# A change to a kernel

A Trainium2 kernel in raw Bass. Each change is traced through the code before it is run; then its result is given, and at the end why.

## The inputs

From the reference program:

~~~python
kernel_name = 'mk_gps_d1_gnn_r8_e88e23'
~~~

The reference program's inputs, by name, type and shape:

~~~text
x: float32 [6250, 256]
src: int32 [100000]
dst: int32 [100000]
L0_gnn_W1: float32 [256, 256]
L0_gnn_att_src1: float32 [4, 64]
L0_gnn_att_dst1: float32 [4, 64]
L0_gnn_b1: float32 [256]
L0_gnn_W2: float32 [256, 256]
L0_gnn_att_src2: float32 [4, 64]
L0_gnn_att_dst2: float32 [4, 64]
L0_gnn_b2: float32 [256]
L0_mix_Wqkv: float32 [1536, 256]
L0_mix_Wout: float32 [256, 512]
L0_mix_bout: float32 [256]
L0_ffn_gate_w: float32 [256, 16]
L0_ffn_gate_b: float32 [16]
L0_ffn_w1: float32 [16, 256, 512]
L0_ffn_b1: float32 [16, 512]
L0_ffn_w2: float32 [16, 512, 256]
L0_ffn_b2: float32 [16, 256]
L0_ffn_gamma: float32 [256]
L0_ffn_beta: float32 [256]
~~~

## The kernel

This version passes the check below. Parts that the changes do not touch are left out, as marked.

~~~python
from contextlib import ExitStack
import numpy as np
import concourse.bass as bass
from concourse import mybir
F32 = mybir.dt.float32
BF16 = mybir.dt.bfloat16
I32 = mybir.dt.int32
U32 = mybir.dt.uint32
ALU = mybir.AluOpType
ACT = mybir.ActivationFunctionType
AX = mybir.AxisListType
ds = bass.ds
P = 128
N = 6250
E = 100000
C = 256
H = 4
CH = C // H
NT = (N + P - 1) // P
# ... lines 20 to 27 left out
GW = C + H
# ... lines 29 to 37 left out
NX = 16
# ... lines 39 to 82 left out
    skewed(eng, NT, BUFS, BUFS, 1, [(o, told(step)) for o, step in stages])
# ... lines 84 to 87 left out
def build(nc, a, out):
# ... lines 89 to 95 left out
    xf_d = scratch("xf_d", ((NT + 1) * P, GW))
    moe_d = scratch("moe_d", ((NT + 1) * P, C))
    spare_d = scratch("spare_d", (2, P, P))
    weights_in = nc.alloc_semaphore(name="weights_in")
    with ExitStack() as top:
# ... lines 101 to 119 left out
        w1 = sb("w1", [P, NX, 2, FF])
        acc = sb("acc", [P, NT + 3, GW])
        extra = acc[:, NT, 0:4 * (NT + 1)].rearrange("p (t c) -> p t c", c=4)
        with ExitStack() as gnn:
            identb = sb("identb", [P, P], BF16, gnn)
            iota = sb("iota", [P, P], BF16, gnn)
            mixM = sb("mixM", [P, 2, C], F32, gnn)
# ... lines 127 to 132 left out
            attention = (xnT_d, eps, wkvT, wq, woutT, zmix, sq, ks, vs, xnT, dotsT, mixM)
# ... lines 134 to 152 left out
            combine = (a, xnT_d, xf_d, moe_d, ident, ones, eps, mixM, hot, extra, w1, weights_in, ahead)
# ... lines 154 to 160 left out
        with ExitStack() as ffn:
            w2 = sb("w2", [P, NX, FF // P, C], F32, ffn)
            b1T = sb("b1T", [P, NX, FF // P], F32, ffn)
            stage(order, a, xf_d, ident, ones, hot, extra, token, expert_f, expert, landed, acc, w1, w1e, w2, b1T, weights_in)
            stage(experts, a, xf_d, moe_d, spare_d, ident, expert, expert_f, token, landed, w1, w1e, w2, b1T, acc, weights_in)
        stage(finish, a, moe_d, out, eps, ident, acc)
    nc.clear_and_free_semaphores([weights_in])
def prepare_edges(nc, a, srcp, ident, identb, ones, iota, eps, code, lower, upper, first_tile, passes, sem):
    with ExitStack() as ctx:
# ... lines 170 to 182 left out
        rows = sb("rows", [1, 2 * P])
# ... lines 184 to 195 left out
        s = {n: sem("e_" + n) for n in ("filled", "loaded", "stored", "consts", "steps", "turned", "rowed", "spread", "tiled", "zeroed")}
# ... lines 197 to 200 left out
        def _(sp):
            sp.dma_start(srcp[0:E].rearrange("(p f) -> p f", p=P // 4), a["src"].rearrange("(p f) -> p f", p=P // 4)).then_inc(s["stored"], 16)
            sp.wait_ge(s["filled"], 3)
            sp.dma_start(srcp[E:NC * CE].rearrange("(p t) -> p t", t=KT), zero_i[0:P - REST, :]).then_inc(s["stored"], 16)
# ... lines 205 to 208 left out
            sp.wait_ge(s["stored"], 32)
# ... lines 210 to 220 left out
        def _(dve):
# ... lines 222 to 239 left out
            dve.wait_ge(s["turned"], 1)
            chain.link(dve.tensor_copy(rows[:], ps[0:1, 0:2 * P]))
            chain.link(dve.tensor_copy(rows_i[:], rows[:, 0:P]))
            chain.link(dve.tensor_scalar(start_i[:], rows_i[:], P - 1, None, ALU.bitwise_and))
            chain.link(dve.tensor_copy(spread_row[:, 0, :], rows[:, 0:NC]))
            dve.tensor_copy(spread_row[:, 1, :], start_i[:, 0:NC]).then_inc(s["rowed"], 1)
            chain.link(dve.tensor_scalar(first_tile[:], rows_i[:, 0:NC], 7, None, ALU.arith_shift_right))
            chain.link(dve.tensor_tensor(span[:], rows[:, P:2 * P], rows[:, 0:P], ALU.subtract))
# ... lines 248 to 254 left out
            chain.link(dve.tensor_tensor(due[:, 0:NC], rows[:, 0:NC], due[:, 0:NC], ALU.subtract))
# ... lines 256 to 272 left out
        def _(pe):
# ... lines 274 to 276 left out
            pe.transpose(ps[0:1, P:2 * P], ends[:, 1:2], ident[:]).then_inc(s["turned"], 1)
            pe.wait_ge(s["rowed"], 1)
            pe.matmul(ps2[:, 0:2 * NC], ones[0:1, :], spread_row[:].rearrange("o a k -> o (a k)"), start=True, stop=True).then_inc(s["spread"], 1)
def project_inputs(nc, a, xnT_d, table, ident, eps, acc, dtab, dotsT, wkvT, wq, woutT, wext1, sem):
    with ExitStack() as ctx:
# ... lines 282 to 301 left out
        loaded, steps, turned, moved = sem("i_loaded"), sem("i_steps"), sem("i_turned"), sem("i_moved")
# ... lines 303 to 316 left out
        def _(dve):
# ... lines 318 to 325 left out
            for g in range(6):
                dve.wait_ge(turned, g + 1)
# ... lines 328 to 339 left out
        def _(pe):
            pe.wait_ge(loaded, 144)
            for g in range(6):
# ... lines 343 to 350 left out
                ins.then_inc(turned, 1)
        first_block.close()
        s = {n: sem("i_" + n) for n in ("x_in0", "x_in1", "x_in2", "x_in3", "xT_out0", "xT_out1", "xT_out2", "xT_out3", "xT_ps", "xT", "h_ps", "h_out",
                                        "h_stored", "stats", "root", "xn", "first", "norm", "tick")}
        block2 = ctx.enter_context(nc.Block())
        @block2.sync
        def _(sp):
            def load(i, q):
# ... lines 359 to 362 left out
            tiles(sp, (0, load))
# ... lines 364 to 371 left out
        def _(dve):
            first, norm = Chain(dve, s["first"]), Chain(dve, s["norm"])
            def stats(i, q):
# ... lines 375 to 377 left out
                dve.bn_aggr(mv[:, q % 2, :], st[:, q % 2, :]).then_inc(s["stats"], 1)
            def normalise(i, q):
                norm.at(i)
                dve.wait_ge(s["root"], i + 1)
# ... lines 382 to 385 left out
            tiles(dve, (1, normalise), (0, stats))
        @block2.scalar
        def _(act):
            def project(i, q):
# ... lines 390 to 392 left out
            def root(i, q):
                act.wait_ge(s["stats"], i + 1)
                act.activation(rs[:, q % 2, 0:1], mv[:, q % 2, 1:2], ACT.Sqrt, bias=eps[:, 0:1]).then_inc(s["root"], 1)
            def turned(i, q):
# ... lines 397 to 403 left out
            tiles(act, (0, root), (1, turned), (1, store_x), (2, project))
# ... lines 405 to 407 left out
        def _(pe):
            def project(i, q):
# ... lines 410 to 415 left out
            def turn(i, q):
# ... lines 417 to 422 left out
            tiles(pe, (1, turn), (2, project))
# ... lines 424 to 434 left out
def bounds(nc, layer, ident, ones, acc, dtab, own, peak, parts, wide, sem):
    with ExitStack() as ctx:
# ... lines 437 to 447 left out
        s = {n: sem(f"bd{layer}_{n}") for n in ("steps", "ends", "turned", "diagonal", "spread")}
        block = ctx.enter_context(nc.Block())
        @block.vector
        def _(dve):
# ... lines 452 to 458 left out
            dve.wait_ge(s["turned"], 1)
# ... lines 460 to 474 left out
        def _(pe):
            pe.wait_ge(s["ends"], 1)
            pe.transpose(ps[0:2 * H, 0:P], ends[:], ident[:]).then_inc(s["turned"], 1)
# ... lines 478 to 482 left out
def maxima(nc, layer, srcp, table, ident, identb, iota, own, peak, parts, wide, windows, sem):
    with ExitStack() as ctx:
# ... lines 485 to 508 left out
        s = {n: sem(f"m{layer}_{n}") for n in ("idx_in", "dwin", "g_in", "pass", "hot", "turned", "hotT", "targets", "placed", "placedT",
                                               "read", "steps", "ends", "tick")}
        block = ctx.enter_context(nc.Block())
        def passes_over(eng, begin, step, end=None):
            rounds = eng.value_load(passes[0:1, 0:1], min_val=1, max_val=NT + 1)
            with eng.Fori(0, rounds) as r:
# ... lines 515 to 538 left out
        def _(dve):
            chain = Chain(dve, s["steps"])
            STEPS = 10
            def step(g, c):
# ... lines 543 to 549 left out
                dve.wait_ge(s["targets"], g + 1)
# ... lines 551 to 586 left out
        def _(act):
            def step(g, c):
                act.wait_ge(s["turned"], g + 1)
# ... lines 590 to 593 left out
        def _(pe):
            def step(g, c):
# ... lines 596 to 598 left out
                ins.then_inc(s["turned"], 1)
# ... lines 600 to 603 left out
                ins.then_inc(s["targets"], 1)
# ... lines 605 to 611 left out
def gat_edges(nc, layer, srcp, table, identb, iota, acc, own, peak, parts, windows, attention, last, sem):
    with ExitStack() as ctx:
# ... lines 614 to 634 left out
        if attention:
            xnT_d, eps, wkvT, wq, woutT, zmix, sq, ks, vs, xnT, dotsT, mixM = attention
            a, table_out, ident, dtab, wext, scratch = last
# ... lines 638 to 646 left out
        else:
            a, xnT_d, xf_d, moe_d, ident, ones, eps, mixM, pair_hot, extra, w1, weights_in, scratch = last
# ... lines 649 to 659 left out
            hidden, xf, xfT, beta, gate = part(C), part(C), part(C), part(C), part(2 * NX).rearrange("p (k e) -> p k e", k=2)
# ... lines 661 to 671 left out
        names = ["idx_in0", "idx_in1", "idx_in2", "idx_in3", "g_in0", "g_in1", "g_in2", "g_in3", "hot", "turned", "hotT", "hotf", "targets", "dwin", "own", "own_weights",
                 "own_terms", "target_read", "logits", "weights", "scaled", "added", "acc", "pass", "dests", "dest_steps", "vsteps", "logit_steps", "tick",
                 "nears", "constants", "rden", "hidden", "fin_turned", "end"]
        if attention:
            names += ["xn_in0", "xn_in1", "keys_ps", "values_ps", "squared", "kvsum", "kvroot", "ks", "vs", "dots", "key",
                      "relu", "projected", "out", "stored"]
        else:
            names += ["x_in0", "x_in1", "mixed", "halves", "moments", "yb", "root", "inverse", "scale", "xf", "stored", "xfT", "gated",
# ... lines 680 to 684 left out
        def chunks(eng, begin, end, *stages):
            rounds = eng.value_load(passes[0:1, 0:1], min_val=1, max_val=NT + 1)
            with eng.Fori(0, rounds) as r:
                def told(step):
                    return lambda c, k, u: step(r * NC + c, c, k, k % 2, r * len(range(k, NC, SLOTS)) + u)
                def tile_of(step):
                    def even(c, k, u):
                        if k % 2 == 0:
                            b = k // 2
                            step(r * NT + (u * TURN + b), u * TURN + b, b, r * len(range(b, NT, TURN)) + u)
                    return even
                begin(r)
                skewed(eng, NC, SLOTS, 2, 2, [(o, tile_of(step) if by_tile else told(step)) for o, step, *by_tile in stages])
                end(r)
            return rounds
        def nothing(r):
            pass
        def new_pass(eng):
            return lambda r: hold(eng, s["pass"], r * 2 + 2, s["tick"])
        def new_dest(eng):
            return lambda r: hold(eng, s["dests"], r + 1, s["tick"])
        def both_new(eng):
            def begin(r):
                new_pass(eng)(r)
                new_dest(eng)(r)
            return begin
        def dest_of(eng, i):
            return eng.value_load(dest[0:1, ds(i, 1)], min_val=0, max_val=NT + 2)
        @block.sync
        def _(sp):
            def load(g, c, q, par, use):
                sp.wait_ge(s["logits"], g + 1)
                sp.dma_start(idx[:, q, :], srcp[ds(c * CE, CE)].rearrange("(p t) -> p t", t=KT)).then_inc(s[f"idx_in{q}"], 16)
            sp.sem_inc(s["stored"], PER_STORE)
            if attention:
                for kc in range(2):
                    sp.dma_start(bias[:, kc:kc + 1], a["L0_gnn_b1"][kc * P:(kc + 1) * P].rearrange("(p o) -> p o", o=1)).then_inc(s["constants"], 16)
                def load_x(t, i, b, use):
# ... lines 723 to 752 stand in the diff
            steps = Chain(pool, s["dest_steps"])
            def dests():
                pool.tensor_scalar(dest[:], iota[0:1, 0:NT], behind[:, 0:1], float(NT + 2), ALU.add, ALU.min).then_inc(s["dests"], 1)
            def gather(g, c, q, par, use):
                pool.wait_ge(s[f"idx_in{q}"], 16 * use + 16)
                hold(pool, s["added"], g + 1, s["tick"])
                for k in range(KT):
                    pool.indirect_dma_start(out=G[:, q, k, :], out_offset=None, in_=table,
                                            in_offset=bass.IndirectOffsetOnAxis(ap=idx[:, q, k:k + 1], axis=0)).then_inc(s[f"g_in{q}"], 16)
            def next_dests(r):
                hold(pool, s["stored"], r * (PER_STORE * NT) + PER_STORE * (NT + 1), s["tick"])
                pool.tensor_scalar(behind[:], behind[:], -SPREAD, None, ALU.add).then_inc(s["dest_steps"], 1)
                hold(pool, s["dest_steps"], r + 2, s["tick"])
                dests()
            if not attention:
                pool.iota(number_i[:], pattern=[[1, NX]], base=0, channel_multiplier=0).then_inc(s["number"], 1)
            steps.link(pool.tensor_scalar(behind[:], passes[:], -1.0, SPREAD, ALU.add, ALU.mult))
            dests()
            chunks(pool, nothing, next_dests, (0, gather))
        @block.vector
        def _(dve):
            dve.sem_inc(s["logits"], SLOTS)
            dve.sem_inc(s["target_read"], 1)
            dve.sem_inc(s["acc"], 4)
            dve.tensor_copy(code_r[:], code[:]).then_inc(s["pass"], 1)
            dve.tensor_copy(window_tile[:], first_tile[:]).then_inc(s["pass"], 1)
            dve.tensor_tensor(own[:], own[:], peak[:], ALU.subtract).then_inc(s["own"], 1)
            dve.wait_ge(s["own_weights"], 1)
            for h in range(H):
                f = acc[:, 0:NT, h * CH:(h + 1) * CH]
                dve.tensor_tensor(f, f, acc[:, 0:NT, C + h:C + h + 1].to_broadcast([P, NT, CH]), ALU.mult).then_inc(s["own_terms"], 1)
            dve.wait_ge(s["own_terms"], H)
            chain, nears = Chain(dve, s["vsteps"]), Chain(dve, s["nears"])
            nears.link(dve.tensor_scalar(closing[:], passes[:], -SPREAD, NT + 2 * SPREAD, ALU.mult, ALU.add))
            STEPS = 1
            logit = Chain(dve, s["logit_steps"])
            target, maximum = (both[:].rearrange("p (k g) h -> p k g h", g=2)[:, :, g, :] for g in range(2))
            def one_hot(g, c, q, par, use):
                for k in range(KT):
                    dve.tensor_scalar(hot[:, par, k, :], iota[:], code_r[:, ds(c * KT + k, 1)], None, ALU.is_equal).then_inc(s["hot"], 1)
# ... lines 793 to 799 stand in the diff
                dve.wait_ge(s["target_read"], g + 2)
                dve.wait_ge(s[f"g_in{q}"], 16 * KT * use + 16 * KT)
# ... lines 802 to 807 stand in the diff
                dve.tensor_tensor(f, f, w, ALU.mult).then_inc(s["scaled"], 1)
            def gain(g, c, q, par, use):
                first = dve.value_load(window_tile[0:1, ds(c, 1)], min_val=0, max_val=NT)
                dve.wait_ge(s["added"], g + 1 + SLOTS)
                for half_of, mask in enumerate((lower, upper)):
                    dve.wait_ge(s["acc"], g * 2 + 4)
                    into = acc[:, ds(first + half_of, 1), :].rearrange("p o f -> p (o f)")
                    dve.scalar_tensor_tensor(into, psA[:, par, 0:GW], mask[:, ds(c, 1)], into, ALU.mult, ALU.add).then_inc(s["acc"], 1)
            def denominators(t, i, b, use):
                dve.wait_ge(s["hidden"], t + 1)
                if attention:
                    dve.wait_ge(s["out"], t * 2 + 2)
                hold(dve, s["acc"], t * 4 + (8 if isinstance(i, int) and i == NT - 1 else 10), s["tick"])
                d = dest_of(dve, i)
                dve.reciprocal(rden[:], acc[:, ds(d, 1), C:GW].rearrange("p o h -> p (o h)")).then_inc(s["rden"], 1)
            def next_pass(r):
                dve.wait_ge(s["acc"], r * (2 * NC) + 2 * NC + 4)
                dve.tensor_scalar(code_r[:], code_r[:], -SPREAD, None, ALU.add).then_inc(s["pass"], 1)
                nears.at(r * 3 + 1)
                nears.link(dve.tensor_scalar(window_tile[:], window_tile[:], 1.0, closing[:, 0:1], ALU.add, ALU.max))
                nears.link(dve.tensor_scalar(closing[:], closing[:], SPREAD, None, ALU.add))
                nears.link(dve.tensor_scalar(window_tile[:], window_tile[:], NT, None, ALU.min))
                dve.sem_inc(s["pass"], 1)
            if attention:
                def sums(t, i, b, use):
                    dve.wait_ge(s["squared"], t + 1)
                    dve.tensor_reduce(ss[:, 0, :], sq.rearrange("p a (g d) -> p (a g) d", d=MD), AX.X, ALU.add).then_inc(s["kvsum"], 1)
                def keys(t, i, b, use):
                    key.at(t * 2)
                    dve.wait_ge(s["kvroot"], t + 1)
                    key.link(dve.reciprocal(ss[:, 2, :], ss[:, 1, :]))
                    key.link(dve.tensor_tensor(rkv[:], ss[:, 2, 0:MH], ss[:, 2, MH:2 * MH], ALU.mult))
                    dve.wait_ge(s["dots"], t + TURN)
                    dve.tensor_tensor(ks.rearrange("p (g d) -> p g d", d=MD), psKV[:, 0, :].rearrange("p (g d) -> p g d", d=MD),
                                      rkv[:].rearrange("p (g d) -> p g d", d=1).to_broadcast([P, MH, MD]), ALU.mult).then_inc(s["ks"], 1)
# ... lines 843 to 849 stand in the diff
                        dve.tensor_scalar(dotsT[h * MD:(h + 1) * MD, hp, h * MD:(h + 1) * MD], psM[h * MD:(h + 1) * MD, hp * P + h * MD:hp * P + (h + 1) * MD],
                                          1.0 / N, None, ALU.mult).then_inc(s["end"], 1)
                dve.wait_ge(s["end"], 9)
                dve.tensor_copy(zmix.rearrange("p k f -> p (k f)"), psKV[:].rearrange("p a f -> p (a f)")).then_inc(s["end"], 1)
                dve.wait_ge(s["end"], 11)
                dve.tensor_copy(mixM[:].rearrange("p k f -> p (k f)"), psM[:, 0:2 * C])
            else:
                steps = Chain(dve, s["end"])
                def stats(t, i, b, use):
                    hold(dve, s["mixed"], t + 1 + TURN, s["tick"])
                    dve.bn_stats(st, psY[:, 0:C]).then_inc(s["halves"], 1)
                    hold(dve, s["halves"], t + 1, s["tick"])
                    dve.bn_aggr(mv, st).then_inc(s["moments"], 1)
                def with_beta(t, i, b, use):
                    d = dest_of(dve, i)
                    dve.wait_ge(s["yb"], t + 1)
                    dve.tensor_tensor(acc[:, ds(d, 1), 0:C].rearrange("p o f -> p (o f)"), psY[:, 0:C], beta, ALU.add).then_inc(s["yb"], 1)
                def scales(t, i, b, use):
                    dve.wait_ge(s["root"], t + 1)
                    dve.reciprocal(rs[:, 1:2], rs[:, 0:1]).then_inc(s["inverse"], 1)
                    dve.wait_ge(s["inverse"], t + 1)
# ... lines 871 to 880 stand in the diff
                for k in range(2):
                    l = masked if k else logits
                    h = pair_hot[:, :, k, :]
                    steps.link(dve.tensor_reduce(top[:, :, k], l, AX.X, ALU.max))
                    steps.link(dve.tensor_tensor(h, l, top[:, :, k:k + 1].to_broadcast([P, NT, NX]), ALU.not_equal))
                    steps.link(dve.scalar_tensor_tensor(h, h, float(NX), wide, ALU.mult, ALU.add))
                    steps.link(dve.tensor_reduce(which[:, :, k], h, AX.X, ALU.min))
                    steps.link(dve.tensor_tensor(h, wide, which[:, :, k:k + 1].to_broadcast([P, NT, NX]), ALU.is_equal))
                    if k == 0:
                        steps.link(dve.scalar_tensor_tensor(masked, h, -3e38, logits, ALU.mult, ALU.add))
                dve.tensor_tensor(gap[:], top[:, :, 1], top[:, :, 0], ALU.subtract).then_inc(s["gap"], 1)
                dve.wait_ge(s["exp"], 1)
                steps.link(dve.tensor_scalar(one[:], gap[:], 1.0, None, ALU.add))
                steps.link(dve.reciprocal(one[:], one[:]))
                steps.link(dve.tensor_tensor(extra[:, 0:NT, 0], one[:], gap[:], ALU.mult))
                dve.tensor_tensor(extra[:, 0:NT, 1], one[:], extra[:, 0:NT, 0], ALU.subtract)
                dve.tensor_copy(extra[:, 0:NT, 2], which[:, :, 0])
                dve.memset(extra[:, 0:NT, 3], 0.0)
                dve.memset(extra[:, NT, :], 0.0)
        @block.scalar
        def _(act):
            act.sem_inc(s["hotT"], 1)
            act.sem_inc(s["hidden"], 1)
            act.wait_ge(s["own"], 1)
            act.activation(acc[:, 0:NT, C:GW], own[:, 0:NT, :], ACT.Exp).then_inc(s["own_weights"], 1)
            def floats(g, c, q, par, use):
                act.wait_ge(s["hot"], g * KT + KT)
                act.wait_ge(s["added"], g + 1)
                act.activation(hotf[:, q, :, :], hot[:, par, :, :], ACT.Copy).then_inc(s["hotf"], 1)
            def turned(g, c, q, par, use):
                act.wait_ge(s["turned"], g + 1)
                act.activation(hotT[:, par, :, :], psT[:], ACT.Copy).then_inc(s["hotT"], 1)
            def exps(g, c, q, par, use):
                act.wait_ge(s["logits"], g + 1 + SLOTS)
                act.activation(G[:, q, :, C:GW], t[:], ACT.Exp).then_inc(s["weights"], 1)
                act.activation(psW[:, 0:KT * H].rearrange("p (k h) -> p k h", h=H), t[:], ACT.Exp).then_inc(s["weights"], 1)
            def divide(t, i, b, use):
                d = dest_of(act, i)
                act.wait_ge(s["rden"], t + 1)
                if not attention:
                    act.wait_ge(s["yb"], t + 1)
                act.wait_ge(s["fin_turned" if attention else "mixed"], t + (1 if attention else TURN))
                for h in range(H):
                    ins = act.activation(hidden[:, h * CH:(h + 1) * CH], acc[:, ds(d, 1), h * CH:(h + 1) * CH].rearrange("p o f -> p (o f)"), ACT.Copy, scale=rden[:, h:h + 1])
                ins.then_inc(s["hidden"], 1)
            if attention:
                def squares(t, i, b, use):
                    act.wait_ge(s["keys_ps"], t + 1 + TURN)
                    act.wait_ge(s["values_ps"], t + 1 + TURN)
                    act.wait_ge(s["kvsum"], t + 1)
                    act.activation(sq, psKV[:], ACT.Square).then_inc(s["squared"], 1)
                    act.wait_ge(s["dots"], t + 1)
                    act.activation(vs[b], psKV[:, 1, :], ACT.Copy).then_inc(s["vs"], 1)
                def roots(t, i, b, use):
                    act.wait_ge(s["kvsum"], t + 2)
                    act.activation(ss[:, 1, :], ss[:, 0, :], ACT.Sqrt, bias=eps[:, 0:1], scale=1.0 / MD).then_inc(s["kvroot"], 1)
                def relu(t, i, b, use):
                    act.wait_ge(s["fin_turned"], t + 2)
                    act.wait_ge(s["projected"], t + 1)
                    for kc in range(2):
                        ins = act.activation(hidT[:, kc, :], psF[:, kc * P:(kc + 1) * P], ACT.Relu, bias=bias[:, kc:kc + 1])
                    ins.then_inc(s["relu"], 1)
                def copies(t, i, b, use):
                    d = dest_of(act, i)
                    act.wait_ge(s["projected"], t + 2)
                    act.wait_ge(s["stored"], t * 16 + 16)
# ... lines 947 to 956 stand in the diff
                def root(t, i, b, use):
                    act.wait_ge(s["moments"], t + 1)
                    act.activation(rs[:, 0:1], mv[:, 1:2], ACT.Sqrt, bias=eps[:, 0:1]).then_inc(s["root"], 1)
                def normalise(t, i, b, use):
                    act.wait_ge(s["scale"], t + 1)
                    act.wait_ge(s["fin_turned"], t + 1)
                    act.wait_ge(s["stored"], t * 32 + 32)
                    act.activation(xf, psY[:, 0:C], ACT.Identity, bias=rs[:, 2:3], scale=rs[:, 1:2]).then_inc(s["xf"], 1)
                def xf_turned(t, i, b, use):
                    act.wait_ge(s["fin_turned"], t + 2)
                    act.wait_ge(s["gated"], t + 1)
                    act.activation(xfT, psX[:, 0:2 * P], ACT.Copy).then_inc(s["xfT"], 1)
# ... lines 969 to 978 stand in the diff
        def _(pe):
            pe.sem_inc(s["added"], SLOTS)
            pe.sem_inc(s["fin_turned"], 1)
            def targets(g, c, q, par, use):
                pe.wait_ge(s["dwin"], g + 1)
                pe.wait_ge(s["hotT"], g + 2)
                pe.wait_ge(s["target_read"], g + 1)
                if attention and later(c, 1):
                    pe.wait_ge(s["scaled"], g)
                for k in range(KT):
                    ins = pe.matmul(psD[:, 2 * k:2 * k + 2, :, :].rearrange("p g c h -> p (g c h)"), hotT[:, par, k, :], dwin[:, par, :], start=True, stop=True)
                ins.then_inc(s["targets"], 1)
            def turn(g, c, q, par, use):
                pe.wait_ge(s["hot"], g * KT + KT)
                pe.wait_ge(s["hotT"], g + 1)
                for k in range(KT):
                    ins = pe.transpose(psT[:, k, :], hot[:, par, k, :], identb[:])
                ins.then_inc(s["turned"], 1)
            def add(g, c, q, par, use):
                pe.wait_ge(s["hotf"], g + 1)
                pe.wait_ge(s["scaled"], g + 1)
                pe.wait_ge(s["acc"], g * 2 + 2)
                for k in range(KT):
                    ins = pe.matmul(psA[:, par, 0:GW], hotf[:, q, k, :], G[:, q, k, :], start=(k == 0), stop=(k == KT - 1))
                ins.then_inc(s["added"], 1)
            if attention:
                def values(t, i, b, use):
                    pe.wait_ge(s[f"xn_in{b}"], 16 * use + 16)
                    pe.wait_ge(s["vs"], t + 1)
                    for kc in range(2):
                        ins = pe.matmul(psKV[:, 1, :], xnT[b][:, kc * P:(kc + 1) * P], wkvT[:, kc, 1, :], start=(kc == 0), stop=(kc == 1))
                    ins.then_inc(s["values_ps"], 1)
                def keys(t, i, b, use):
                    pe.wait_ge(s["ks"], t + 1)
                    for kc in range(2):
                        ins = pe.matmul(psKV[:, 0, :], xnT[b][:, kc * P:(kc + 1) * P], wkvT[:, kc, 0, :], start=(kc == 0), stop=(kc == 1))
                    ins.then_inc(s["keys_ps"], 1)
                def dots(t, i, b, use):
                    pe.wait_ge(s["ks"], t + 2)
                    pe.wait_ge(s["vs"], t + 2)
                    r = rows_of(i)
                    for hp in range(4):
                        ins = pe.matmul(psM[:, hp * P:(hp + 1) * P], vs[b][0:r, hp * P:(hp + 1) * P], ks[0:r, hp * P:(hp + 1) * P],
                                        start=(not later(i, 1) and hp == 0), stop=(r == LAST), skip_group_check=True)
                    ins.then_inc(s["dots"], 1)
                def fin_turn(t, i, b, use):
                    pe.wait_ge(s["hidden"], t + 2)
                    pe.wait_ge(s["out"], t * 2 + 4)
                    for kc in range(2):
                        ins = pe.transpose(psF[:, kc * P:(kc + 1) * P], hidden[:, kc * P:(kc + 1) * P], ident[:])
                    ins.then_inc(s["fin_turned"], 1)
                def project(t, i, b, use):
                    pe.wait_ge(s["relu"], t + 1)
                    for kc in range(2):
                        ins = pe.matmul(psF[:, 0:HW], hidT[:, kc, :], wext[:, kc, :], start=(kc == 0), stop=(kc == 1))
                    ins.then_inc(s["projected"], 1)
                pe.sem_inc(s["dots"], TURN)
# ... lines 1036 to 1042 stand in the diff
                ins.then_inc(s["end"], 1)
                pe.wait_ge(s["end"], 10)
                for kc in range(2):
                    for hp in range(4):
                        ins = pe.matmul(psM[:, kc * C:(kc + 1) * C], wq[:, hp, kc * P:(kc + 1) * P], zmix[:, hp, :], start=(hp == 0), stop=(hp == 3))
                ins.then_inc(s["end"], 1)
            else:
                def mix(t, i, b, use):
                    pe.wait_ge(s[f"x_in{b}"], 32 * use + 32)
                    pe.wait_ge(s["hidden"], t + 2)
                    pe.wait_ge(s["xf"], t + 1)
                    for kc in range(2):
                        pe.matmul(psY[:, 0:C], xnT[b][:, kc * P:(kc + 1) * P], mixM[:, kc, :], start=(kc == 0), stop=False)
                    pe.matmul(psY[:, 0:C], ident[:], x[b], start=False, stop=False)
                    pe.matmul(psY[:, 0:C], ones[0:1, :], bias[0:1, 0:C], start=False, stop=False)
                    pe.matmul(psY[:, 0:C], ident[:], hidden, start=False, stop=True).then_inc(s["mixed"], 1)
                def fin_turn(t, i, b, use):
                    pe.wait_ge(s["xf"], t + 2)
                    pe.wait_ge(s["xfT"], t + 1)
                    for kc in range(2):
                        ins = pe.transpose(psX[:, kc * P:(kc + 1) * P], xf[:, kc * P:(kc + 1) * P], ident[:])
                    ins.then_inc(s["fin_turned"], 1)
                def gates(t, i, b, use):
                    pe.wait_ge(s["xfT"], t + 2)
                    pe.wait_ge(s["gate_logits"], t + 1)
                    for kc in range(2):
                        ins = pe.matmul(psG[:, 0:NX], xfT[:, kc * P:(kc + 1) * P], gate[:, kc, :], start=(kc == 0), stop=(kc == 1))
# ... lines 1070 to 1078 stand in the diff
            return ctx.enter_context(nc.sbuf_tensor(name, shape, dt))
        GROUP = 3
        groups = [range(g, min(g + GROUP, NT)) for g in range(0, NT, GROUP)]
        rest = w1e[:].rearrange("p a k f -> p (a k f)")[:, NT * 2 * NX:]
        b1, across, before, number = rest[0:NX * FF // P, 0:P], rest[:, P:2 * P], rest[:, 2 * P:3 * P], rest[:, 3 * P:3 * P + NT]
        work = sb("order_work", [P, 4 * NT * NX])
        size = NT * NX
        rank, both = (work[:, o:o + size].rearrange("p (t e) -> p t e", e=NX) for o in (0, 3 * size))
        total, carry = (work[:, o:o + size].rearrange("p (e t) -> p e t", t=NT) for o in (size, 2 * size))
        picked = both
        slots = work[:, 0:4 * GROUP * P].rearrange("p (b m f) -> p b m f", b=2, f=P)
        places = work[:, 4 * GROUP * P:4 * GROUP * (P + XT)].rearrange("p (b m f) -> p b m f", b=2, f=XT)
        none, found = work[:, 0:XT], work[:, XT:2 * XT]
        prev = sb("xprev", [P, NX])
        count = sb("xcount", [P, NX])
        count_i = sb("xcount_i", [P, NX], I32)
        ntiles = sb("ntiles", [P, NX])
        upto = sb("upto", [P, NX])
        columns = sb("xcolumns", [NX, 2])
        before_i = sb("xbefore_i", [1, XT], I32)
        earlier, idle = acc[0:1, NT + 1, 0:XT], acc[0:1, NT + 1, XT:2 * XT]
        past = sb("past", [NX, XT])
        first = sb("xfirst", [P, NX])
        row = work[:, size:size + 2 * NT].rearrange("p (t k) -> p t k", k=2)
        row_i = sb("row_i", [P, NT, 2], I32)
        part_i = sb("part_i", [P, NT, 2], I32)
        listed = 4 * GROUP * (P + XT)
        slot, tile = (work[:, listed + 2 * NT * k:listed + 2 * NT * (k + 1)].rearrange("p (t k) -> p t k", k=2) for k in range(2))
        number_i = sb("onumber_i", [P, NT], I32)
        across_i = sb("across_i", [P, P], I32)
        spare = sb("ospare", [P, 1])
        ps = [ctx.enter_context(nc.psum_tensor(f"ops{n}", [P, 512], F32)) for n in range(4)]
        psL = ctx.enter_context(nc.psum_tensor("opsL", [P, 512], F32))
        psB = ctx.enter_context(nc.psum_tensor("opsB", [P, 512], F32))
        psE = ctx.enter_context(nc.psum_tensor("opsE", [P, 512], F32))
        s = {n: sem("o_" + n) for n in ("consts", "steps", "both", "ranked", "pads", "slots", "places", "tokens", "listed", "b1", "b1T", "extra",
                                        "upto", "column", "past", "owner")}
        block = ctx.enter_context(nc.Block())
# ... lines 1117 to 1119 left out
        def _(sp):
            sp.dma_start(xf_d.rearrange("(t p) c -> p t c", p=P)[:, :, C:GW], extra).then_inc(s["extra"], 16)
# ... lines 1122 to 1235 left out
def experts(nc, a, xf_d, moe_d, spare_d, ident, expert, expert_f, token, landed, w1, w1e, w2, b1T, acc, weights_in, sem):
    with ExitStack() as ctx:
# ... lines 1238 to 1251 left out
        s = {n: sem("x_" + n) for n in ("x0", "x1", "x2", "x3", "turned", "xT", "w1e", "hid_ps", "hidT", "o_ps", "o", "b2_0", "b2_1", "scaled", "summed0", "summed1", "source", "target", "share", "tick")}
# ... lines 1253 to 1268 left out
        def _(act):
            def turned(j, q):
                act.wait_ge(s["turned"], j + 1)
# ... lines 1272 to 1285 left out
            pairs(act, (0, weights), (0, turned), (3, scale))
        @block.vector
        def _(dve):
# ... lines 1289 to 1294 left out
            def relu(j, q):
# ... lines 1296 to 1302 left out
            def number(j, q):
                if later(j, BUFS):
                    hold(dve, s["turned"], j - BUFS + 1, s["tick"])
# ... lines 1306 to 1317 left out
            pairs(dve, (0, number), (6, number_again), (6, result), (3, shares), (4, relu))
        @block.tensor
        def _(pe):
            def turn(j, q):
# ... lines 1322 to 1326 left out
                ins.then_inc(s["turned"], 1)
# ... lines 1328 to 1346 left out
            pairs(pe, (0, turn), (3, down), (1, up))
        @block.gpsimd
        def _(pool):
            def gather(j, q):
                hold(pool, s["source"], j + 1, s["tick"])
                pool.indirect_dma_start(out=x[:, q, :], out_offset=None, in_=xf_d,
                                        in_offset=bass.IndirectOffsetOnAxis(ap=source[:, q:q + 1], axis=0)).then_inc(s[f"x{q}"], 16)
            def add(j, q):
# ... lines 1355 to 1359 left out
                pool.indirect_dma_start(out=moe_d, out_offset=bass.IndirectOffsetOnAxis(ap=target[:, q % 2:q % 2 + 1], axis=0),
# ... lines 1361 to 1366 left out
def finish(nc, a, moe_d, out, eps, ident, acc, sem):
    with ExitStack() as ctx:
# ... lines 1369 to 1380 left out
        s = {n: sem("f_" + n) for n in ("loaded", "halves", "stats", "root", "reciprocal", "centred", "inverse", "summed", "o", "tick")}
# ... lines 1382 to 1388 left out
        def _(sp):
            sp.dma_start(gamma[:], a["L0_ffn_gamma"].rearrange("(o e) -> o e", o=1).to_broadcast([P, C])).then_inc(s["loaded"], 16)
            def load(i, q):
                if later(i, DEEP):
                    sp.wait_ge(s["centred"], i - DEEP + 1)
                sp.dma_start(moe[:, q, :], moe_d[ds(i * P, P), :]).then_inc(s[f"moe{q}"], 16)
            deep(sp, (0, load))
        @block.gpsimd
        def _(pool):
            def store(i, q):
                r = rows_of(i)
                pool.wait_ge(s["o"], i + 1)
                pool.dma_start(out[ds(i * P, r), :], o[0:r, q, :]).then_inc(s[f"out{q}"], 16)
            deep(pool, (0, store))
# ... lines 1403 to 1405 left out
        def _(act):
            def root(i, q):
                act.wait_ge(s["stats"], i + 1)
                act.activation(rs[:, q % BUFS, 0:1], mv[:, q % BUFS, 1:2], ACT.Sqrt, bias=eps[:, 0:1]).then_inc(s["root"], 1)
# ... lines 1410 to 1419 left out
            deep(act, (4, copy), (1, root), (2, invert))
        @block.vector
        def _(dve):
            def stats(i, q):
                dve.wait_ge(s[f"moe{q}"], (i - q) * 2 + 16)
                dve.bn_stats(st[:, q % BUFS, :], moe[:, q, :]).then_inc(s["halves"], 1)
            def moments(i, q):
                if later(i, BUFS):
                    dve.wait_ge(s["root"], i - BUFS + 1)
                    dve.wait_ge(s["centred"], i - BUFS + 1)
                hold(dve, s["halves"], i + 1, s["tick"])
                dve.bn_aggr(mv[:, q % BUFS, :], st[:, q % BUFS, :]).then_inc(s["stats"], 1)
            def centre(i, q):
                dve.wait_ge(s["stats"], i + 1)
# ... lines 1434 to 1436 left out
            def invert(i, q):
                dve.wait_ge(s["root"], i + 1)
# ... lines 1439 to 1442 left out
            deep(dve, (1, moments), (0, stats), (2, invert), (2, centre))
# ... lines 1444 to 1471 left out
~~~

## The check

Each version is built for the chip and then run in the instruction-level simulator with its race detector on. The run must end, and the outputs must be finite and agree with the reference within bounds. A version can fail by a data race, a semaphore race, a deadlock, NaN or inf, wrong values, a read of memory that it has not written, or a refusal by the build. The simulator fills memory that was never written with NaN and refuses most reads of bytes that still belong to an earlier tile.

## Change 1, to the kernel above

~~~diff
--- before.py
+++ after.py
@@ -723,30 +723,21 @@
                     sp.wait_ge(s["values_ps"], t + 1)
                     sp.wait_ge(s["keys_ps"], t + 1)
                     sp.dma_start(xnT[b], xnT_d[ds(i, 1), :, :].rearrange("o p f -> (o p) f")).then_inc(s[f"xn_in{b}"], 16)
-                def store(t, i, b, use):
-                    d = dest_of(sp, i)
-                    sp.wait_ge(s["out"], t * 2 + 6)
-                    sp.dma_start(table_out[ds(i * P, P), :], acc[:, ds(d, 1), :].rearrange("p o f -> p (o f)")).then_inc(s["stored"], 16)
-                rounds = chunks(sp, both_new(sp), nothing, (0, load), (0, load_x, True), (8, store, True))
+                rounds = chunks(sp, new_pass(sp), nothing, (0, load), (1, load_x, True))
             else:
                 sp.dma_start(bias[0:1, 0:C], a["L0_gnn_b2"].rearrange("(o c) -> o c", o=1)).then_inc(s["constants"], 16)
                 sp.dma_start(bias[0:1, C:2 * C], a["L0_mix_bout"].rearrange("(o c) -> o c", o=1)).then_inc(s["constants"], 16)
                 sp.dma_start(beta, a["L0_ffn_beta"].rearrange("(o c) -> o c", o=1).to_broadcast([P, C])).then_inc(s["constants"], 16)
                 sp.dma_start(gate, a["L0_ffn_gate_w"].rearrange("(k p) e -> p k e", p=P)).then_inc(s["constants"], 16)
+                for rows in (xf_d, moe_d):
+                    sp.dma_start(rows[NT * P:(NT + 1) * P, 0:C], mixM[:, 0, :]).then_inc(s["constants"], 16)
                 sp.dma_start(gbias, a["L0_ffn_gate_b"].rearrange("(o e) -> o e", o=1).to_broadcast([P, NX])).then_inc(s["constants"], 16)
                 def load_x(t, i, b, use):
                     n = rows_of(i)
                     sp.wait_ge(s["mixed"], t + 1)
                     sp.dma_start(x[b][0:n, :], a["x"][ds(i * P, n), :]).then_inc(s[f"x_in{b}"], 16)
                     sp.dma_start(xnT[b], xnT_d[ds(i, 1), :, :].rearrange("o p f -> (o p) f")).then_inc(s[f"x_in{b}"], 16)
-                def store(t, i, b, use):
-                    sp.wait_ge(s["xf"], t + 2)
-                    sp.dma_start(xf_d[ds(i * P, P), 0:C], xf).then_inc(s["stored"], 16)
-                    sp.dma_start(moe_d[ds(i * P, P), :], xf).then_inc(s["stored"], 16)
-                rounds = chunks(sp, both_new(sp), nothing, (0, load), (3, load_x, True), (8, store, True))
-                for rows in (xf_d, moe_d):
-                    sp.dma_start(rows[NT * P:(NT + 1) * P, 0:C], xf).then_inc(s["constants"], 16)
-                sp.wait_ge(s["constants"], 112)
+                rounds = chunks(sp, new_pass(sp), nothing, (0, load), (6, load_x, True))
             hold(sp, s["stored"], rounds * (PER_STORE * NT) + PER_STORE, s["tick"])
         @block.gpsimd
         def _(pool):
@@ -793,7 +784,7 @@
                 tile = dve.value_load(window_tile[0:1, ds(c, 1)], min_val=0, max_val=NT)
                 chain.at(g * STEPS)
                 blend(dve, chain, dwin[:, par, :], half[:, par, :], parts, tile, lower[:, ds(c, 1)], upper[:, ds(c, 1)]).then_inc(s["dwin"], 1)
-            def weigh(g, c, q, par, use):
+            def edge_logits(g, c, q, par, use):
                 logit.at(g * 2)
                 dve.wait_ge(s["targets"], g + 1)
                 dve.tensor_reduce(both[:], (psD if attention else psD[:]).rearrange("p k c h -> p k h c"), AX.X, ALU.add).then_inc(s["target_read"], 1)
@@ -802,6 +793,7 @@
                 logit.link(dve.tensor_tensor(z[:], target, G[:, q, :, C:GW], ALU.add))
                 logit.link(dve.scalar_tensor_tensor(z[:], z[:], SLOPE, z[:], ALU.mult, ALU.max))
                 dve.tensor_tensor(t[:], z[:], maximum, ALU.subtract).then_inc(s["logits"], 1)
+            def edge_scale(g, c, q, par, use):
                 dve.wait_ge(s["weights"], g * 2 + 2)
                 f = G[:, q, :, 0:C].rearrange("p k (h c) -> p k h c", h=H)
                 w = psW[:, 0:KT * H].rearrange("p (k h c) -> p k h c", k=KT, c=1).to_broadcast([P, KT, H, CH])
@@ -843,7 +835,7 @@
                 key = Chain(dve, s["key"])
                 dve.sem_inc(s["kvsum"], 1)
                 dve.sem_inc(s["ks"], 1)
-                rounds = chunks(dve, both_new(dve), next_pass, (0, one_hot), (4, keys, True), (1, weigh), (2, gain), (4, denominators, True), (3, sums, True))
+                rounds = chunks(dve, both_new(dve), next_pass, (1, edge_logits), (0, one_hot), (6, keys, True), (1, edge_scale), (3, gain), (5, denominators, True), (5, sums, True))
                 hold(dve, s["dots"], rounds * NT + TURN, s["tick"])
                 for hp in range(4):
                     for h in range(2):
@@ -871,10 +863,10 @@
                     dve.scalar_tensor_tensor(rs[:, 2:3], mv[:, 0:1], -1.0, rs[:, 1:2], ALU.mult, ALU.mult).then_inc(s["scale"], 1)
                 dve.wait_ge(s["number"], 1)
                 steps.link(dve.tensor_copy(number[:], number_i[:]))
-                dve.wait_ge(s["constants"], 80)
+                dve.wait_ge(s["constants"], 112)
                 dve.tensor_tensor(bias[0:1, 0:C], bias[0:1, 0:C], bias[0:1, C:2 * C], ALU.add).then_inc(s["bias"], 1)
                 dve.memset(acc[:, NT + 2, :], 4.0).then_inc(s["yb"], 1)
-                rounds = chunks(dve, both_new(dve), next_pass, (0, one_hot), (7, scales, True), (1, weigh), (2, gain), (4, denominators, True), (6, stats, True), (6, with_beta, True))
+                rounds = chunks(dve, both_new(dve), next_pass, (1, edge_logits), (0, one_hot), (8, scales, True), (1, edge_scale), (3, gain), (5, denominators, True), (7, stats, True), (7, with_beta, True))
                 hold(dve, s["gate_logits"], rounds * NT + 1, s["tick"])
                 steps.link(dve.tensor_tensor(logits, logits, gbias.rearrange("p (t e) -> p t e", t=1).to_broadcast([P, NT, NX]), ALU.add))
                 wide = number[:].rearrange("p (t e) -> p t e", t=1).to_broadcast([P, NT, NX])
@@ -947,10 +939,14 @@
                     act.wait_ge(s["hidden"], t + (2 if isinstance(i, int) and i == NT - 1 else 3))
                     act.activation(acc[:, ds(d, 1), :].rearrange("p o f -> p (o f)"), psF[:, 0:GW], ACT.Copy).then_inc(s["out"], 1)
                     act.activation(dtab[:, ds(d, 1), :].rearrange("p o f -> p (o f)"), psF[:, GW:HW], ACT.Copy).then_inc(s["out"], 1)
+                def store(t, i, b, use):
+                    d = dest_of(act, i)
+                    act.wait_ge(s["out"], t * 2 + 6)
+                    act.dma_start(table_out[ds(i * P, P), :], acc[:, ds(d, 1), :].rearrange("p o f -> p (o f)")).then_inc(s["stored"], 16)
                 act.sem_inc(s["vs"], 1)
                 act.sem_inc(s["out"], 4)
                 act.wait_ge(s["constants"], 32)
-                chunks(act, new_dest(act), nothing, (4, roots, True), (5, divide, True), (0, floats), (0, turned), (3, squares, True), (1, exps), (6, relu, True), (7, copies, True))
+                chunks(act, new_dest(act), nothing, (9, store, True), (6, roots, True), (1, exps), (0, floats), (0, turned), (6, divide, True), (5, squares, True), (7, relu, True), (8, copies, True))
             else:
                 for e in range(0, NX - 4, 4):
                     act.dma_start(w1[:, e:e + 4, :, :], a["L0_ffn_w1"][e:e + 4].rearrange("e (k p) f -> p e k f", p=P)).then_inc(weights_in, 16)
@@ -969,10 +965,14 @@
                 def gates(t, i, b, use):
                     act.wait_ge(s["gated"], t + 2)
                     act.activation(logits[:, ds(i, 1), :].rearrange("p o f -> p (o f)"), psG[:, 0:NX], ACT.Copy).then_inc(s["gate_logits"], 1)
+                def store(t, i, b, use):
+                    act.wait_ge(s["xf"], t + 2)
+                    act.dma_start(xf_d[ds(i * P, P), 0:C], xf).then_inc(s["stored"], 16)
+                    act.dma_start(moe_d[ds(i * P, P), :], xf).then_inc(s["stored"], 16)
                 act.sem_inc(s["xf"], 1)
                 act.sem_inc(s["xfT"], 1)
                 act.sem_inc(s["gate_logits"], 1)
-                chunks(act, new_dest(act), nothing, (7, root, True), (11, gates, True), (9, xf_turned, True), (5, divide, True), (0, floats), (0, turned), (1, exps), (7, normalise, True))
+                chunks(act, new_dest(act), nothing, (9, store, True), (8, root, True), (1, exps), (0, floats), (0, turned), (12, gates, True), (10, xf_turned, True), (6, divide, True), (8, normalise, True))
                 act.wait_ge(s["gap"], 1)
                 act.activation(gap[:], gap[:], ACT.Exp).then_inc(s["exp"], 1)
         @block.tensor
@@ -1036,7 +1036,7 @@
                 pe.sem_inc(s["values_ps"], TURN)
                 pe.sem_inc(s["keys_ps"], TURN)
                 pe.sem_inc(s["projected"], 1)
-                chunks(pe, nothing, nothing, (5, dots, True), (1, targets), (0, turn), (7, project, True), (6, fin_turn, True), (2, add), (1, values, True), (2, keys, True))
+                chunks(pe, nothing, nothing, (1, targets), (8, project, True), (0, turn), (7, fin_turn, True), (7, dots, True), (2, add), (3, values, True), (4, keys, True))
                 pe.wait_ge(s["end"], 8)
                 for hp in range(4):
                     ins = pe.matmul(psKV[:, hp // 2, (hp % 2) * C:(hp % 2 + 1) * C], dotsT[:, hp, :], woutT[:, hp, :], start=True, stop=True)
@@ -1070,9 +1070,9 @@
                     ins.then_inc(s["gated"], 1)
                 pe.sem_inc(s["mixed"], TURN)
                 pe.sem_inc(s["gated"], 1)
-                pe.wait_ge(s["constants"], 80)
+                pe.wait_ge(s["constants"], 112)
                 pe.wait_ge(s["bias"], 1)
-                chunks(pe, nothing, nothing, (8, fin_turn, True), (6, mix, True), (10, gates, True), (1, targets), (0, turn), (2, add))
+                chunks(pe, nothing, nothing, (1, targets), (7, mix, True), (11, gates, True), (0, turn), (9, fin_turn, True), (2, add))
 def order(nc, a, xf_d, ident, ones, hot, extra, token, expert_f, expert, landed, acc, w1, w1e, w2, b1T, weights_in, sem):
     with ExitStack() as ctx:
         def sb(name, shape, dt=F32):
~~~

### Trace

1. Hunks in order.
   - SP, attention: `store` leaves SP, `both_new(sp)` becomes `new_pass(sp)`, `load_x` offset 0→1.
   - SP, last layer: `store` leaves, the pad rows of `xf_d`/`moe_d` are written early from `mixM[:, 0, :]` on `constants`, the final 112 wait goes, `load_x` 3→6.
   - DVE: `weigh` splits into `edge_logits` and `edge_scale`; stage lists are reordered and shifted; the `constants` wait becomes 112.
   - ACT: gains `store` (`table_out`, `xf_d`, `moe_d`, `stored`) in both layers; offsets shift.
   - PE: offsets and order shift in both layers; the `constants` wait becomes 112.

2. Numbers. N=6250 gives NT=49. Step n of an engine runs chunk n−o of a stage. `tile_of` fires on even k, so tile t of a stage with offset o runs at step 2t+o. Round arithmetic (`r * (2 * NC)`, `r * NT`, 10 against 8 in `denominators`) agrees with NC=98, two chunks per tile, SLOTS=4, TURN=2. The body of `skewed` is left out.

3. `constants`. Before `chunks`, SP now issues bias, bias, beta, gate, two pad rows and gbias: 7×16=112. DVE and PE wait for 112, the full total, so no partial count stands for a particular DMA. ACT's `wait_ge(s["constants"], 32)` is in the attention layer, which issues exactly two. Closed.

4. Is `mixM` written before the pad DMAs? The attention layer ends with `dve.tensor_copy(mixM[:]...)`; `combine` receives the same `mixM`, and `mix` already reads it there, in a later stage and block. The source is [128, 256] F32 and the destination is 128 rows by C columns. Do the pad values matter? The rows start at NT*P, beyond every printed tile store and beyond what `finish` outputs. The old filler was the last `xf`, equally arbitrary, and `extra[:, NT, :]` is zeroed. Finite filler suffices. Closed.

5. Chunk pipeline on DVE: `edge_logits`(n−1), `one_hot`(n), `edge_scale`(n−1), `gain`(n−3). PE: `targets`(n−1), `turn`(n), `add`(n−2). ACT: `exps`(n−1), `floats`(n), `turned`(n).
   - `edge_logits`(n−1) needs `targets`(n−1), first on PE at step n. That needs `dwin` and `hotT` of n−1, both from step n−1. Nothing asks for `one_hot`(n), so putting logits first makes no cycle.
   - `exps`(n−1) needs those logits; `edge_scale`(n−1) needs `exps`. On ACT only `store` and `roots`/`root` stand before `exps`.
   - `add`(g) at g+2 needs `scaled` g+1 (step g+1), `hotf`, and `acc` ≥ 2g+2, met by `gain`(g−2) at step g+1.
   - `gain`(g) at g+3 needs `add`(g) from g+2. Trip 0: `added` starts at 4 and becomes 5, as awaited.

6. Does the split break a reuse? `t` is written by `edge_logits`(g) and read by both activations of `exps`(g−1). `edge_scale`(g−1) waited `weights` ≥ 2g one step earlier on DVE. For `hot[:, par]`, `one_hot`(n) overwrites chunk n−2: `edge_logits`(n−2) waited for its targets, hence for `turn`(n−2), and `edge_scale`(n−2) waited for `exps`(n−2), which stands behind `floats`(n−2) on strict-FIFO ACT. `dwin[:, par]` is covered by the same targets wait. `psW` is rewritten by `exps`(g) after `logits`(g), which stands behind `edge_scale`(g−1) on strict-FIFO DVE.

7. PSUM banks. In the attention layer `targets`(g) waits `scaled` ≥ g (chunk 0 of a round lacks this wait; there `dwin` ≥ g+1 serves, from `one_hot`(g) issued behind `edge_scale`(g−1) on DVE), so a bank possibly shared by `psD` and `psW` is left by `edge_scale`(g−1) before PE writes. Conversely `exps`(g) follows `logits`(g), which follows `targets`(g). `psA` alternates by `par`, with `acc` and `added` as in step 5. The Trainium skill's PSUM page makes any two engines in one bank and quadrant an error; the exact allocation is left out, but these waits separate the printed pairs.

8. Attention tiles, steps for tile t: `load_x` 2t+1, `values` 2t+3, `keys` on PE 2t+4, `squares` and `sums` 2t+5, `roots` and DVE `keys` 2t+6, `dots` and `fin_turn` 2t+7, `divide` 2t+6, `relu` 2t+7, `project` and `copies` 2t+8, `store` 2t+9.
   - `values`(t) waits `vs` ≥ t+1: `squares`(t−1), also step 2t+3. That needs `keys_ps` from 2t+2 and `dots`(t−3) from 2t+1; PE's earlier instructions at that step need only earlier results or `hot`(n). No cycle.
   - PE `keys`(t) waits DVE `keys`(t−1), both at 2t+4; that waits `roots`(t−1), which precedes `exps`, and `dots`(t−2) from 2t+3. PE `keys` is last in its step. No cycle.
   - `sums`(t) waits `squares`(t) in the same step; all ACT needs first (logits, hot) is issued earlier on DVE.
   - `copies`(t) waits `hidden` ≥ t+3: `divide`(t+1), same step 2t+8 and earlier in the ACT list. The last tile asks only t+2.
   - `denominators`(t) at 2t+5 wants `acc` ≥ 4t+10: gains 0..2t+2, the last placed just before it in that step. Tile 48 asks 200=4+2·98.

9. ACT waiting on its own stores. `copies`(t) wants `stored` ≥ 16t+16: SP's initial 16 plus t stores; `store`(t−1) is issued at 2t+7, before 2t+8. `store`(t) wants `out` ≥ 2t+6=4+2(t+1), both copies of tile t, issued one step before. In the last layer `normalise`(t) at 2t+8 wants 32t+32, with `store`(t−1) issued at 2t+7. `xf` is therefore not overwritten before both DMAs land. Full counts are awaited, as the Trainium skill's DMA page requires.

10. Last layer: `load_x` 2t+6, `mix` 2t+7, `stats` and `with_beta` 2t+7, `root`, `scales`, `normalise` 2t+8, `fin_turn` 2t+9, `xf_turned` 2t+10, `gates` PE 2t+11 and ACT 2t+12. `mix`(t) needs `divide`(t) and `normalise`(t−1), both 2t+6. `scales`(t) needs `root`(t), ahead of `exps`. `normalise`(t) follows `divide`(t+1), which waits `yb` ≥ t+2, so `with_beta`(t) has left `psY`. For tile 48 no such divide follows; `scale` of 48 is issued after `with_beta`(48) on FIFO DVE. Closed.

11. The dropped `new_dest` on SP. At a round change tile 48 has b=0 and the next tile 0 also has b=0, while `values_ps` ≥ 50 counts only 48 finished tiles beyond the seed of 2. Is `xnT[0]` overwritten early? `new_pass` needs `pass` from `next_pass`, issued on DVE after `sums`(48) and DVE `keys`(48); `squares`(48) had waited both `keys_ps` and `values_ps` of tile 48. In the last layer `stats`(48) had waited `mixed`. The idx slots likewise follow all `edge_logits`. Closed.

12. `dest` is now read on ACT by `store`. ACT's `new_dest` starts each round, and pool rewrites `dest` only after `hold(pool, s["stored"], ...)` over all 49 stores, each following its load. SP no longer reads it.

13. No fault found. The riskiest accesses are SP's loads at a round boundary without `dests`, closed by DVE issuing `next_pass` after tile 48's waits, and `copies`/`normalise` waiting on ACT's own DMA, closed by `store` standing one step earlier. The residual doubt is in `skewed` and the PSUM allocation, which are left out. The forecast is a pass.

Verdict before the run: it passes the check (chance of passing: 84 in 100).

### Result

The version passed the check. It also gave the right result on a Trainium2 chip.

## Why change 1 passed

A near version failed with a data race:

~~~text
RaceCondition: Single-core race (core 0)
WRITE(w1) without proper synchronization with prior op READ(w1) that updates g1_constants to 112, but this WRITE only waited on g1_constants >= 80 since its last clear or decrement (32 increments before that are not counted). The prior op is SDMA packets on HWDGE queue of SP (qSPDynamicHW) engines 0,1,2,3,4,5,6,7,8,9,10,11,12,13,14,15 (#415 on engine 0).
Prior Instruction I-7778 :  SP DMACopy out=[dt.float32@moe_d_set+1605632:[[256, 128], [1, 256]]] in=[dt.float32@w1_set+13568:[[16384, 128], [1, 256]]] queue=qSPDynamicHW mode=Copy oob_is_err=True cce_op=AluOpType.bypass single_packet=False ant_dge_precooked=True  update:S[g1_constants]+=16
[cut]
~~~

From that version to this one (the hunks that bear on the fault; one other is left out):

~~~diff
--- before.py
+++ after.py
@@ -730,4 +730,6 @@
                 sp.dma_start(beta, a["L0_ffn_beta"].rearrange("(o c) -> o c", o=1).to_broadcast([P, C])).then_inc(s["constants"], 16)
                 sp.dma_start(gate, a["L0_ffn_gate_w"].rearrange("(k p) e -> p k e", p=P)).then_inc(s["constants"], 16)
+                for rows in (xf_d, moe_d):
+                    sp.dma_start(rows[NT * P:(NT + 1) * P, 0:C], mixM[:, 0, :]).then_inc(s["constants"], 16)
                 sp.dma_start(gbias, a["L0_ffn_gate_b"].rearrange("(o e) -> o e", o=1).to_broadcast([P, NX])).then_inc(s["constants"], 16)
                 def load_x(t, i, b, use):
@@ -736,9 +738,5 @@
                     sp.dma_start(x[b][0:n, :], a["x"][ds(i * P, n), :]).then_inc(s[f"x_in{b}"], 16)
                     sp.dma_start(xnT[b], xnT_d[ds(i, 1), :, :].rearrange("o p f -> (o p) f")).then_inc(s[f"x_in{b}"], 16)
-                rounds = chunks(sp, nothing, nothing, (0, load), (6, load_x, True))
-                sp.wait_ge(s["xf"], 2)
-                for rows in (xf_d, moe_d):
-                    sp.dma_start(rows[NT * P:(NT + 1) * P, 0:C], xf).then_inc(s["constants"], 16)
-                sp.wait_ge(s["constants"], 112)
+                rounds = chunks(sp, new_pass(sp), nothing, (0, load), (6, load_x, True))
             hold(sp, s["stored"], rounds * (PER_STORE * NT) + PER_STORE, s["tick"])
         @block.gpsimd
@@ -866,5 +864,5 @@
                 dve.wait_ge(s["number"], 1)
                 steps.link(dve.tensor_copy(number[:], number_i[:]))
-                dve.wait_ge(s["constants"], 80)
+                dve.wait_ge(s["constants"], 112)
                 dve.tensor_tensor(bias[0:1, 0:C], bias[0:1, 0:C], bias[0:1, C:2 * C], ALU.add).then_inc(s["bias"], 1)
                 dve.memset(acc[:, NT + 2, :], 4.0).then_inc(s["yb"], 1)
@@ -1073,5 +1071,5 @@
                 pe.sem_inc(s["mixed"], TURN)
                 pe.sem_inc(s["gated"], 1)
-                pe.wait_ge(s["constants"], 80)
+                pe.wait_ge(s["constants"], 112)
                 pe.wait_ge(s["bias"], 1)
                 chunks(pe, nothing, nothing, (1, targets), (7, mix, True), (11, gates, True), (0, turn), (9, fin_turn, True), (2, add))
~~~

The pass was easiest to lose at the pad rows. The old filler was `xf`, a live buffer that `normalise` rewrites for every tile. With SP's `store` and its `sp.wait_ge(s["xf"], t + 2)` gone to ACT, SP no longer knows that the last `normalise` is done.

The near version kept `xf` after the loop behind `sp.wait_ge(s["xf"], 2)`. With the seed of 1 that proves only tile 0. The message names the pad DMA to `moe_d`: its offset 1605632 is 49·128·256, the row `NT * P`, and it reads `w1`, where `xf` evidently lies. It also names a later WRITE to `w1` that had waited only for 80 of the 112. That write is cut off; likely it is ACT's `normalise`, which has no wait on the pad DMAs and would know of 80 only through DVE and PE.

Here the source is `mixM[:, 0, :]`, which no printed line of this layer writes. The DMAs go out before `chunks`, and DVE and PE wait for 7·16 = 112 before theirs. The deciding rule comes from the message: an engine's overwrite must be properly synchronized with the DMA that reads those bytes, here by knowing `g1_constants` at its full 112. The Trainium skill's DMA page agrees that only the full count proves completion.

In the kernel before the change, `store` on SP waited for 50 at tile 48 before the pads.

The trace in hindsight. The forecast was right. Steps 3 and 4 decide the pads: all 112 are awaited and `mixM` is filled by the attention layer before. Step 4 calls `xf` only "equally arbitrary" filler and misses that reading it was the hazard. Step 13 ranks other accesses as riskier. Recounts of 2t+6, 200, 16t+16 and 50 agree with the code. Step 7 and all stage timing rest on the left-out PSUM allocation and `skewed`; the simulator's pass settles both doubts for the simulator, and the chip run gave the right result.

To carry over. When a store moves to another engine, check what its wait also ordered on the old queue, above all later DMAs that read the same reused buffer. Count whether the remaining wait covers the last tile or only the first.
